# A change to a kernel

A Trainium2 kernel in raw Bass. Each change is traced through the code before it is run; then its result is given, and at the end why.

## The inputs

From the reference program:

~~~python
kernel_name = 'mk_perceiver_d1_seqx_r4_c975f2'
~~~

The reference program's inputs, by name, type and shape:

~~~text
x: float32 [1, 256, 256]
ctx_1024: float32 [1, 4096, 256]
L0_attn_w_attn: float32 [768, 256]
L0_attn_w_proj: float32 [256, 256]
L0_ffn_Wg: float32 [8, 256]
L0_ffn_W1: float32 [8, 512, 256]
L0_ffn_W2: float32 [8, 256, 512]
L0_ffn_W3: float32 [8, 512, 256]
~~~

## The kernel

This version passes the check below. Parts that the changes do not touch are left out, as marked.

~~~python
import math
from contextlib import ExitStack
import concourse.bass as bass
import concourse.mybir as mybir
FP32 = mybir.dt.float32
FP32R = mybir.dt.float32r
ALU = mybir.AluOpType
ACT = mybir.ActivationFunctionType
AX = mybir.AxisListType
P = 128
T, C, S = 256, 256, 4096
TB, KC = T // P, C // P
CH = 512
NCH = S // CH
NT = CH // P
NH, HD = 16, 16
HPT = P // HD
NO = NH // HPT
E, H, CAP = 8, 512, 32
KH = H // P
EG = E // 4
EPS = 1e-5
MASKED = -1e30
TAKEN = -3e38
SLOPES = [2.0 ** (-0.5 * (h + 1)) for h in range(NH)]
WARM_BEFORE_NORM_0 = 9
WARM_BEFORE_NORM_2 = 8
WARM_PER_ROUND = 4
S_TILES = [(i, b) for i in range(NCH - 3) for b in range(TB)] + [(i, b) for b in range(TB) for i in range(NCH - 3, NCH)]
P_TILES = [(0, 0), (1, 0)] + [t for i in range(2, NCH) for t in ((i, 0), (i - 2, 1))] + [(NCH - 2, 1), (NCH - 1, 1)]
S_AT = {t: n for n, t in enumerate(S_TILES)}
P_AT = {t: n for n, t in enumerate(P_TILES)}
SB, PB, KB = 4, 3, 5
POOL_V_LO = 3
NU = 3 * 4
def unit(n):
    rnd, r = divmod(n, 4)
    return (0, [(o, u) for o in range(NO) for u in range(2)], P, r) if rnd == 0 else \
        (1, [(rnd - 1, u) for u in range(2)], 2 * P, r)
ACT_COPIES = (3, 5, 7, 8)
DVE_COPIES = tuple(n for n in range(NU) if n not in ACT_COPIES)
def build(nc, x, ctx_t, ctx_v, w_qkv, w_proj, w_gate, w_up, w_down, out):
    es = ExitStack()
    with es:
        def sem(name):
            return es.enter_context(nc.semaphore(name))
        cursor = [(nc.sbuf_base + 63) // 64 * 64]
        def at(name, shape, offset, dtype=FP32):
            return nc.alloc_sbuf_tensor_at(name, shape, dtype, offset=offset)
        def region(size):
            first = cursor[0]
            cursor[0] += (size * 4 + 63) // 64 * 64
            return first
        def sb(name, shape, dtype=FP32):
            return at(name, shape, region(math.prod(shape[1:])), dtype)
        x_sb = sb("x_sb", [P, TB, C])
        wqkv_sb = sb("wqkv_sb", [P, KC, 3 * C])
        wproj_sb = sb("wproj_sb", [P, NO, C])
        wg_sb = sb("wg_sb", [P, KC, E])
        ident = sb("ident", [P, P])
        power = sb("power", [P, 1])
        headmask = sb("headmask", [P, HPT])
        qmask = sb("qmask", [P, 2])
        onespad = sb("onespad", [P, 3 * HD])
        slot_no = sb("slot_no", [P, CAP])
        ones_row = sb("ones_row", [E, T])
        stats = sb("stats", [P, TB, 6])
        meanvar = sb("meanvar", [P, TB, 2])
        vareps = sb("vareps", [P, TB])
        rstd = sb("rstd", [P, TB])
# ... lines 71 to 93 left out
        split_probs = region(2 * PB * CH)
# ... lines 95 to 100 left out
        def carve(name, shape, region_at):
            first = region_at[0]
            region_at[0] += (math.prod(shape[1:]) * 4 + 63) // 64 * 64
            return at(name, shape, first)
        k_T = carve("k_T", [P, NO, T], over_v)
        q_m = carve("q_m", [P, 2, NO, T], over_v)
        att = carve("att", [P, 4, 4 * P], over_v)
        att_T1 = carve("att_T1", [P, 2, 4, 4 * P], over_v)
        att_T = [att_T0[:, :, :], att_T1[:, 0], att_T1[:, 1]]
        assert over_v[0] <= room + NCH * NT * (C + 2) * 4
        room = region(NH * 3 * P)
        bias = at("bias", [P, NH, 3 * P], room)
        over_bias = [room]
        over_bias_end = cursor[0]
        y_T = sb("y_T", [P, NO, T])
        UW = 32 * NH // 2
        vpad = sb("vpad", [P, TB, 2 * (UW + HD)])
        v_slots = [vpad[:, b].rearrange("p (u n) -> p u n", u=2)[:, :, 0:UW].rearrange(
            "p u (m d) -> p u m d", d=32)[:, :, :, 0:HD] for b in range(TB)]
        nmax = sb("nmax", [P, NU, 4])
        r_T = at("r_T", [P, NO, T], split_probs + PB * CH * 4)
        over_v = [over_v_first]
        rel = sb("rel", [P, 3 * P])
        scores = carve("scores", [E, T], over_v)
        work = carve("work", [E, T], over_v)
        expd = carve("expd", [E, T], over_v)
        taken = carve("taken", [E, T], over_v)
# ... lines 128 to 142 left out
        assert over_bias[0] <= over_bias_end
        assert cursor[0] <= 229368, cursor[0]
        banks = [es.enter_context(nc.psum_tensor(f"bank{i}", [P, 512], FP32)) for i in range(8)]
        s_bank, t_bank, o_bank = banks[0:4], [banks[4], banks[5], banks[0]], banks[6:8]
        ln_ps = [banks[i][:, 0:C].rearrange("p (k t) -> p k t", k=KC) for i in (2, 7)]
        k_ps, q_ps = ([banks[i][:, 0:C].rearrange("p (m t) -> p m t", m=2) for i in pair] for pair in ((1, 4), (0, 5)))
        v_ps = [banks[i][:, 0:C] for i in (4, 7)]
        as_bank, at_bank = banks[0:4], banks[6:8]
        y_bank = [[banks[4], banks[5]], [banks[5], banks[4]]]
        proj_ps = [banks[4][:, C:2 * C], banks[3][:, 0:C]]
        router_ps = banks[0][0:E, 0:T]
        place_ps = [banks[1][:, 0:TB * E], banks[4][:, 0:TB * E]]
        xg_ps = [banks[3][:, 0:E * CAP], banks[2][:, 0:E * CAP]]
        scatter_ps = banks[0][:, :].rearrange("p (g b t) -> p g b t", g=EG, b=TB)
        up_ps = [[banks[4], banks[5]], [banks[6], banks[7]]]
        hT_ps = [banks[1], banks[0]]
        down_ps = [banks[2][:, 0:C], banks[3][:, 0:C]]
        moe_ps = [banks[4][:, 0:C], banks[5][:, 0:C]]
        x_loaded = sem("x_loaded")
        k_loaded = [sem(f"k_loaded{j}") for j in range(KB)]
# ... lines 163 to 169 left out
        const_step = sem("const_step")
        ident_ready = sem("ident_ready")
        power_ready = sem("power_ready")
        consts_ready = sem("consts_ready")
# ... lines 174 to 176 left out
        rstd_ready = sem("rstd_ready")
        xn_ready = sem("xn_ready")
# ... lines 179 to 193 left out
        p_hi_ready = sem("p_hi_ready")
        p_lo_ready = sem("p_lo_ready")
        values_ready = sem("values_ready")
        qkv_in_psum = sem("qkv_in_psum")
        q_ready = [sem(f"q_ready{b}") for b in range(TB)]
        k_ready = sem("k_ready")
        vpad_ready = sem("vpad_ready")
        rel_step = sem("rel_step")
        rel_ready = sem("rel_ready")
        bias_ready = sem("bias_ready")
        vzero_ready = sem("vzero_ready")
        ascores_ready = sem("ascores_ready")
        biased_ready = sem("biased_ready")
        aprobs_ready = sem("aprobs_ready")
        aprobsT_in_psum = sem("aprobsT_in_psum")
        copied_act = sem("copied_act")
        copied_dve = sem("copied_dve")
        y_in_psum = sem("y_in_psum")
        y_T_ready = sem("y_T_ready")
        proj_ready = sem("proj_ready")
        x_added = sem("x_added")
        router_in_psum = sem("router_in_psum")
        scores_kept = sem("scores_kept")
        round_ready = sem("round_ready")
        xn_hi_ready = sem("xn_hi_ready")
        xn_lo_ready = sem("xn_lo_ready")
        expd_ready = sem("expd_ready")
# ... lines 221 to 242 left out
        def wait_copied(eng, n):
            if n in ACT_COPIES:
                eng.wait_ge(copied_act, ACT_COPIES.index(n) + 1)
            else:
                eng.wait_ge(copied_dve, DVE_COPIES.index(n) + 1)
        block = es.enter_context(nc.Block())
        @block.sync
        def _(sync):
            sync.dma_start(x_sb[:, :, :], x).then_inc(x_loaded, 16)
            for i in range(KB):
                sync.dma_start(k_in[i][:, :, :], ctx_t[i]).then_inc(k_loaded[i], 16)
# ... lines 254 to 274 left out
        def _(pool):
            nc.gpsimd.memset(ident[:, :], 0.0).then_inc(const_step, 1)
            nc.gpsimd.memset(power[:, :], -0.5).then_inc(power_ready, 1)
            pool.wait_ge(const_step, 1)
            nc.gpsimd.affine_select(out=ident[:, :], in_=ident[:, :], compare_op=ALU.not_equal, fill=1.0, base=0,
                                    pattern=[[-1, P]], channel_multiplier=1).then_inc(ident_ready, 1)
            def rstd_of(n, b):
                pool.wait_ge(vareps_ready, TB * n + b + 1)
                nc.gpsimd.tensor_tensor(rstd[:, b:b + 1], vareps[:, b:b + 1], power[:, :],
                                        ALU.pow).then_inc(rstd_ready, 1)
            pool.wait_ge(power_ready, 1)
            for b in range(TB):
                rstd_of(0, b)
            nc.gpsimd.iota(rel[:, 0:2 * P], pattern=[[1, 2 * P]], base=-P, channel_multiplier=-1,
                           allow_small_or_imprecise_dtypes=True).then_inc(rel_step, 1)
            nc.gpsimd.iota(rel[:, 2 * P:], pattern=[[1, P]], base=0, channel_multiplier=-1,
                           allow_small_or_imprecise_dtypes=True).then_inc(rel_step, 1)
            pool.wait_ge(rel_step, 2)
            nc.gpsimd.affine_select(out=rel[:, 0:2 * P], in_=rel[:, 0:2 * P], compare_op=ALU.is_ge, fill=MASKED,
                                    base=P, pattern=[[-1, 2 * P]], channel_multiplier=1).then_inc(rel_ready, 1)
            nc.gpsimd.affine_select(out=rel[:, 2 * P:], in_=rel[:, 2 * P:], compare_op=ALU.is_ge, fill=MASKED,
                                    base=0, pattern=[[-1, P]], channel_multiplier=1).then_inc(rel_ready, 1)
            nc.gpsimd.memset(headmask[:, :], HD ** -0.5).then_inc(const_step, 1)
            nc.gpsimd.memset(ones_row[:, :], 1.0).then_inc(consts_ready, 1)
            nc.gpsimd.iota(slot_no[:, :], pattern=[[1, CAP]], base=1, channel_multiplier=0,
                           allow_small_or_imprecise_dtypes=True).then_inc(consts_ready, 1)
            pool.wait_ge(const_step, 2)
            nc.gpsimd.affine_select(out=headmask[:, :], in_=headmask[:, :], compare_op=ALU.is_ge, fill=0.0, base=0,
                                    pattern=[[-HD, HPT]], channel_multiplier=1).then_inc(const_step, 1)
            pool.wait_ge(const_step, 3)
            nc.gpsimd.affine_select(out=headmask[:, :], in_=headmask[:, :], compare_op=ALU.is_ge, fill=0.0,
                                    base=HD - 1, pattern=[[HD, HPT]],
                                    channel_multiplier=-1).then_inc(consts_ready, 1)
            nc.gpsimd.memset(vpad[:, :, :], 0.0).then_inc(vzero_ready, 1)
            nc.gpsimd.memset(onespad[:, :], 0.0).then_inc(const_step, 1)
            pool.wait_ge(const_step, 4)
            nc.gpsimd.memset(onespad[:, HD:2 * HD], 1.0).then_inc(consts_ready, 1)
            nc.gpsimd.memset(v_hi[:, :, :, C:C + 1].bitcast(FP32), 1.0).then_inc(v_ones_ready, 1)
            nc.gpsimd.memset(v_hi[:, :, :, C + 1:C + 2].bitcast(FP32), 0.0).then_inc(v_ones_ready, 1)
            def bias_heads(first, end):
                for h in range(first, end):
                    nc.gpsimd.tensor_scalar(bias[:, h], rel[:, :], SLOPES[h], None, ALU.mult).then_inc(bias_ready, 1)
            def split_v_hi(i):
                pool.wait_ge(v_loaded[i], 16)
                nc.gpsimd.tensor_copy(v_hi[:, i, :, 0:C], v_in[:, i]).then_inc(v_hi_ready, 1)
            def split_v_lo(i):
                pool.wait_ge(v_hi_ready, i + 1)
                for n in range(NT):
                    last = nc.gpsimd.tensor_tensor(v_lo[:, i, n], v_in[:, i, n], v_hi[:, i, n, 0:C].bitcast(FP32),
                                                   ALU.subtract)
                last.then_inc(v_lo_ready, 1)
            pool.wait_ge(rel_ready, 2)
            bias_heads(0, 2 * POOL_V_LO - 2)
            for i in range(POOL_V_LO):
# ... lines 329 to 336 left out
            for b in range(TB):
                rstd_of(2, b)
            pool.wait_ge(xn_hi_ready, 1)
            nc.gpsimd.tensor_tensor(xn_lo, xn[:, :, :], xn_hi.bitcast(FP32), ALU.subtract).then_inc(xn_lo_ready, 1)
            pool.wait_ge(onehot_ready, TB)
            pool.wait_ge(pw_ready, 1)
            nc.gpsimd.tensor_tensor(weighted[:, :, :].rearrange("p b (e j) -> p (b e) j", j=CAP),
                                    onehot.rearrange("p b (e j) -> p (b e) j", j=CAP).bitcast(FP32),
                                    pw[:, :].unsqueeze(2).to_broadcast([P, TB * E, CAP]),
                                    ALU.mult).then_inc(weighted_ready, 1)
        @block.vector
        def _(dve):
            steps = [0]
            def step(ins):
                steps[0] += 1
                ins.then_inc(dve_step, 1)
                dve.wait_ge(dve_step, steps[0])
            def norm_stats(b):
                step(nc.vector.bn_stats(stats[:, b], x_sb[:, b]))
                step(nc.vector.bn_aggr(meanvar[:, b], stats[:, b]))
                nc.vector.tensor_scalar(vareps[:, b:b + 1], meanvar[:, b, 1:2], EPS, None,
                                        ALU.add).then_inc(vareps_ready, 1)
            def norm_apply(n, b):
                dve.wait_ge(rstd_ready, TB * n + b + 1)
                nc.vector.tensor_scalar(xn[:, b], x_sb[:, b], meanvar[:, b, 0:1], rstd[:, b:b + 1], ALU.subtract,
                                        ALU.mult).then_inc(xn_ready, 1)
            dve.wait_ge(x_loaded, 16)
            for b in range(TB):
# ... lines 365 to 376 left out
            def split_k_lo(i):
                dve.wait_ge(k_hi_ready, i + 1)
                nc.vector.tensor_tensor(k_lo[i % KB][:, :, :], k_in[i % KB][:, :, :],
                                        k_hi[i % KB][:, :, :].bitcast(FP32),
                                        ALU.subtract).then_inc(k_lo_ready, 2)
            def split_v_lo(i):
                dve.wait_ge(v_lo_ready, i)
                dve.wait_ge(v_hi_ready, i + 1)
                nc.vector.tensor_tensor(v_lo[:, i], v_in[:, i], v_hi[:, i, :, 0:C].bitcast(FP32),
                                        ALU.subtract).then_inc(v_lo_ready, 1)
            def chunk_max(i, b):
                n = S_AT[i, b]
                dve.wait_ge(scores_kept_s, n + 1)
                nc.vector.tensor_reduce(chunkneg[:, b, i:i + 1], scores_sb[:, b, i], AX.X, ALU.max,
                                        negate=True).then_inc(chunkmax_ready, 1)
            def row_max(b):
                dve.wait_ge(chunkmax_ready, S_AT[NCH - 1, b] + 1)
                nc.vector.tensor_reduce(negmax[:, b:b + 1], chunkneg[:, b], AX.X, ALU.min).then_inc(negmax_ready, 1)
            def lo_of(i, b):
                h = P_AT[i, b]
                dve.wait_ge(p_hi_ready, h + 1)
                nc.vector.tensor_tensor(p_lo[:, h % PB].rearrange("p n q -> p (n q)"), t_bank[h % PB][:, :],
                                        p_hi[:, h % PB].rearrange("p n q -> p (n q)").bitcast(FP32),
                                        ALU.subtract).then_inc(p_lo_ready, 1)
            def add_attention(b):
                dve.wait_ge(values_ready, P_AT[NCH - 1, b] + 1)
                step(nc.vector.reciprocal(rdenom[:, b:b + 1], o_bank[b][:, C:C + 1]))
                step(nc.vector.scalar_tensor_tensor(x_sb[:, b], o_bank[b][:, 0:C], rdenom[:, b:b + 1], x_sb[:, b],
                                                    ALU.mult, ALU.add))
# ... lines 406 to 422 left out
            lo_of(*P_TILES[2])
            for i in range(POOL_V_LO, NCH):
                split_v_lo(i)
                for h in (2 * i - 3, 2 * i - 2):
                    lo_of(*P_TILES[h])
            lo_of(*P_TILES[TB * NCH - 3])
            dve.wait_ge(consts_ready, 4)
            nc.vector.tensor_reduce(qmask[:, :], headmask[:, :].rearrange("p (r u) -> p u r", u=2), AX.X,
                                    ALU.add).then_inc(qmask_ready, 1)
            lo_of(*P_TILES[TB * NCH - 2])
            add_attention(0)
            norm_stats(0)
            lo_of(*P_TILES[TB * NCH - 1])
            norm_apply(1, 0)
            add_attention(1)
            norm_stats(1)
            norm_apply(1, 1)
            def bias_unit(n):
                b, heads, keys, r = unit(n)
                dve.wait_ge(ascores_ready, n // 4 + 1)
                dve.wait_ge(bias_ready, NH)
                if n >= 4:
                    dve.wait_ge(aprobsT_in_psum, n - 3)
                at = (1 - b) * 2 * P
                for m, (o, u) in enumerate(heads):
                    last = nc.vector.tensor_tensor_reduce(
                        out=att[:, n % 4, m * keys:(m + 1) * keys], in0=as_bank[r][:, m * keys:(m + 1) * keys],
                        in1=bias[:, HPT * o + 2 * r + u, at:at + keys], scale=-1.0, scalar=-MASKED, op0=ALU.add,
                        op1=ALU.min, accum_out=nmax[:, n, m:m + 1])
                last.then_inc(biased_ready, 1)
            def copy_transposed(n):
                dve.wait_ge(aprobsT_in_psum, n + 1)
                nc.vector.tensor_copy(att_T[n // 4][:, n % 4], at_bank[n % 2][:, :]).then_inc(copied_dve, 1)
            def normalize_y(o, b):
                cols = slice(b * P, (b + 1) * P)
                dve.wait_ge(y_in_psum, TB * b + o + 1)
                step(nc.vector.reciprocal(r_T[:, o, cols], y_bank[b][o][:, P:2 * P]))
                nc.vector.tensor_tensor(y_T[:, o, cols], y_bank[b][o][:, 0:P], r_T[:, o, cols],
                                        ALU.mult).then_inc(y_T_ready, 1)
            def add_projected(b):
                dve.wait_ge(proj_ready, b + 1)
                nc.vector.tensor_tensor(x_sb[:, b], proj_ps[b], x_sb[:, b], ALU.add).then_inc(x_added, 1)
                dve.wait_ge(x_added, b + 1)
                norm_stats(b)
            for n in range(4):
                bias_unit(n)
            dve.wait_ge(qkv_in_psum, 5)
            dve.wait_ge(qmask_ready, 1)
            nc.vector.tensor_scalar(q_m[:, 0, :, P:2 * P], q_ps[1], qmask[:, 0:1], None, ALU.mult)
            nc.vector.tensor_scalar(q_m[:, 1, :, P:2 * P], q_ps[1], qmask[:, 1:2], None, ALU.mult).then_inc(q_ready[1], 1)
            copy_transposed(0)
            bias_unit(4)
            copy_transposed(1)
            bias_unit(5)
            copy_transposed(2)
            bias_unit(6)
            bias_unit(7)
            copy_transposed(4)
            normalize_y(0, 0)
            normalize_y(1, 0)
            bias_unit(8)
            bias_unit(9)
            copy_transposed(6)
            bias_unit(10)
            bias_unit(11)
            add_projected(0)
            copy_transposed(9)
            normalize_y(0, 1)
            copy_transposed(10)
            norm_apply(2, 0)
            copy_transposed(11)
            normalize_y(1, 1)
            add_projected(1)
            norm_apply(2, 1)
            dve.wait_ge(router_in_psum, 1)
            for r in range(CAP // 8):
                best = top[:, 8 * r:8 * r + 8]
                left = router_ps if r == 0 else work[:, :]
                step(nc.vector.max(best, left))
                if r == 0:
                    nc.vector.tensor_scalar(negtop[:, :], top[:, 0:1], -1.0, None, ALU.mult)
                nc.vector.match_replace(out=work[:, :], in_to_replace=best, in_values=left,
                                        imm_value=TAKEN).then_inc(round_ready, 1)
# ... lines 506 to 509 left out
            step(nc.vector.tensor_tensor_scan(place[:, 0], ones_row[:, :], taken[:, :], 0.0, ALU.mult, ALU.add))
            nc.vector.tensor_tensor(place[:, 0], place[:, 0], taken[:, :], ALU.mult).then_inc(place_ready, 1)
            dve.wait_ge(expd_ready, 1)
            nc.vector.tensor_tensor_reduce(out=expd[:, :], in0=expd[:, :], in1=taken[:, :], scale=1.0, scalar=0.0,
                                           op0=ALU.mult, op1=ALU.add, accum_out=wsum[:, :]).then_inc(wsum_ready, 1)
            dve.wait_ge(place_in_psum, 1)
            for b in range(TB):
# ... lines 517 to 521 left out
            step(nc.vector.reciprocal(wsum[:, :], wsum[:, :]))
            nc.vector.tensor_scalar(place[:, 1], expd[:, :], wsum[:, :], None, ALU.mult).then_inc(weight_ready, 1)
            dve.wait_ge(place_in_psum, 2)
            nc.vector.tensor_copy(pw[:, :], place_ps[1]).then_inc(pw_ready, 1)
            dve.wait_ge(xg_in_psum, 2)
            nc.vector.tensor_copy(xg_T[:, 1], xg_ps[1]).then_inc(xg1_ready, 1)
            for g in range(EG):
                dve.wait_ge(silu_ready, g + 1)
                dve.wait_ge(up_in_psum, g + 1)
                nc.vector.tensor_tensor(act[:, g], up_ps[g][1][:, :], act[:, g], ALU.mult).then_inc(act_ready, 1)
            for g in range(EG):
                dve.wait_ge(down_in_psum, g + 1)
                nc.vector.tensor_copy(y_e[:, g], down_ps[g]).then_inc(y_e_ready, 1)
            for b in range(TB):
                dve.wait_ge(moe_in_psum, b + 1)
                nc.vector.tensor_tensor(x_out[:, b], moe_ps[b], x_sb[:, b], ALU.add).then_inc(x_final, 1)
        @block.scalar
        def _(scalar):
            def norm_T(n, b):
                scalar.wait_ge(xnT_in_psum, TB * n + b + 1)
                nc.scalar.activation(xnT[:, :, b * P:(b + 1) * P], ln_ps[b], ACT.Copy).then_inc(xnT_ready, 1)
            def split_k_hi(i):
                scalar.wait_ge(k_loaded[i % KB], 16 * (i // KB + 1))
                nc.scalar.activation(k_hi[i % KB][:, :, :], k_in[i % KB][:, :, :], ACT.Copy).then_inc(k_hi_ready, 1)
            def keep_scores(i, b):
                n = S_AT[i, b]
                scalar.wait_ge(scores_in_psum, n + 1)
                nc.scalar.activation(scores_sb[:, b, i], s_bank[n % SB][:, :], ACT.Copy).then_inc(scores_kept_s, 1)
            def exps(i, b):
                scalar.wait_ge(negmax_ready, b + 1)
                scalar.wait_ge(scores_kept_s, S_AT[i, b] + 1)
                nc.scalar.activation(scores_sb[:, b, i], scores_sb[:, b, i], ACT.Exp,
                                     bias=negmax[:, b:b + 1]).then_inc(probs_ready, 1)
            def hi_of(i, b):
                h = P_AT[i, b]
                scalar.wait_ge(probsT_in_psum, h + 1)
                nc.scalar.activation(p_hi[:, h % PB].rearrange("p n q -> p (n q)"), t_bank[h % PB][:, :],
                                     ACT.Copy).then_inc(p_hi_ready, 1)
            split_k_hi(0)
            for b in range(TB):
                scalar.wait_ge(xnT_in_psum, b + 1)
                nc.scalar.activation(q_hi[:, :, b * P:(b + 1) * P], ln_ps[b], ACT.Copy).then_inc(q_hi_ready, 1)
            split_k_hi(1)
            for i in range(NCH - 3):
# ... lines 566 to 581 left out
            for h in range(2, TB * NCH):
                hi_of(*P_TILES[h])
                if h + 2 < TB * NCH:
                    exps(*P_TILES[h + 2])
            norm_T(1, 0)
            def copy_v(b):
                scalar.wait_ge(qkv_in_psum, 3 * b + 3)
                nc.scalar.activation(v_slots[b], v_ps[b].rearrange("p (u m d) -> p u m d", u=2, d=HD),
                                     ACT.Copy).then_inc(vpad_ready, 1)
            def copy_k(b):
                scalar.wait_ge(qkv_in_psum, 3 * b + 1)
                nc.scalar.activation(k_T[:, :, b * P:(b + 1) * P], k_ps[b], ACT.Copy).then_inc(k_ready, 1)
            def exp_unit(n):
                b, heads, keys, r = unit(n)
                scalar.wait_ge(biased_ready, n + 1)
                for m in range(len(heads)):
                    here = att[:, n % 4, m * keys:(m + 1) * keys]
                    last = nc.scalar.activation(here, here, ACT.Exp, bias=nmax[:, n, m:m + 1], scale=-1.0)
                last.then_inc(aprobs_ready, 1)
            def copy_transposed(n):
                scalar.wait_ge(aprobsT_in_psum, n + 1)
                nc.scalar.activation(att_T[n // 4][:, n % 4], at_bank[n % 2][:, :], ACT.Copy).then_inc(copied_act, 1)
            copy_k(0)
            scalar.wait_ge(qkv_in_psum, 2)
            scalar.wait_ge(qmask_ready, 1)
            nc.scalar.activation(q_m[:, 0, :, 0:P], q_ps[0], ACT.Copy, scale=qmask[:, 0:1])
            nc.scalar.activation(q_m[:, 1, :, 0:P], q_ps[0], ACT.Copy, scale=qmask[:, 1:2]).then_inc(q_ready[0], 1)
            scalar.wait_ge(vzero_ready, 1)
            copy_v(0)
            norm_T(1, 1)
            exp_unit(0)
            copy_k(1)
            exp_unit(1)
            copy_v(1)
            exp_unit(2)
            exp_unit(3)
            exp_unit(4)
            copy_transposed(3)
            exp_unit(5)
            exp_unit(6)
            copy_transposed(5)
            exp_unit(7)
            exp_unit(8)
            copy_transposed(7)
            exp_unit(9)
            copy_transposed(8)
            exp_unit(10)
            exp_unit(11)
            for b in range(TB):
                norm_T(2, b)
            scalar.wait_ge(xn_ready, 3 * TB)
            nc.scalar.activation(xn_hi, xn[:, :, :], ACT.Copy).then_inc(xn_hi_ready, 1)
            scalar.wait_ge(scores_kept, 1)
            nc.scalar.activation(expd[:, :], scores[:, :], ACT.Exp, bias=negtop[:, :]).then_inc(expd_ready, 1)
            scalar.wait_ge(xg_in_psum, 1)
            nc.scalar.activation(xg_T[:, 0], xg_ps[0], ACT.Copy).then_inc(xg0_ready, 1)
            def silu(g):
                scalar.wait_ge(gate_in_psum, g + 1)
                nc.scalar.activation(act[:, g], up_ps[g][0][:, :], ACT.Silu).then_inc(silu_ready, 1)
            def copy_hidden(g):
                scalar.wait_ge(hT_in_psum, g + 1)
                nc.scalar.activation(h_T[:, g].rearrange("p k n -> p (k n)"), hT_ps[g][:, :],
                                     ACT.Copy).then_inc(hT_ready, 1)
            silu(0)
            silu(1)
            copy_hidden(0)
            scalar.wait_ge(scatter_in_psum, 1)
            nc.scalar.activation(scatter[:, :, :, :], scatter_ps, ACT.Copy).then_inc(scatter_ready, 1)
            copy_hidden(1)
        @block.tensor
        def _(pe):
            def norm_T(n, b):
                pe.wait_ge(xn_ready, TB * n + b + 1)
                for k in range(KC):
                    last = nc.tensor.transpose(ln_ps[b][:, k], xn[:, b, k * P:(k + 1) * P], ident[:, :])
                last.then_inc(xnT_in_psum, 1)
            def keep_warm(bank, times):
                for _ in range(times):
                    nc.tensor.matmul(bank[:, 0:P], ident[:, :], ident[:, :], start=True, stop=True)
# ... lines 661 to 683 left out
            def transpose_of(i, b):
                h = P_AT[i, b]
                pe.wait_ge(probs_ready, h + 1)
                if h >= PB:
                    pe.wait_ge(p_lo_ready, h - PB + 1)
                for n in range(NT):
                    last = nc.tensor.transpose(t_bank[h % PB][:, n * P:(n + 1) * P],
                                               scores_sb[:, b, i, n * P:(n + 1) * P], ident[:, :])
                last.then_inc(probsT_in_psum, 1)
            def values_of(i, b):
                h = P_AT[i, b]
                pe.wait_ge(p_lo_ready, h + 1)
                pe.wait_ge(v_lo_ready, i + 1)
                hi, lo = o_bank[b][:, 0:C + 2], o_bank[b][:, 0:C]
                for n in range(NT):
                    nc.tensor.matmul(hi, p_hi[:, h % PB, n], v_hi[:, i, n], start=(i == 0 and n == 0), stop=False)
                    nc.tensor.matmul(lo, p_hi[:, h % PB, n], v_lo[:, i, n], start=False, stop=False)
                    last = nc.tensor.matmul(hi, p_lo[:, h % PB, n], v_hi[:, i, n], start=False,
                                            stop=(i == NCH - 1 and n == NT - 1))
                last.then_inc(values_ready, 1)
# ... lines 704 to 722 left out
            pe.wait_ge(p_lo_ready, TB * NCH)
            def scores_round(rnd):
                b = min(rnd, 1)
                pe.wait_ge(k_ready, b + 1)
                pe.wait_ge(q_ready[b], 1)
                if rnd:
                    pe.wait_ge(biased_ready, 4 * rnd)
                _, heads, keys, _ = unit(4 * rnd)
                for m, (o, u) in enumerate(heads):
                    for r in range(4):
                        rows = slice(32 * r, 32 * r + 32)
                        last = nc.tensor.matmul(as_bank[r][:, m * keys:(m + 1) * keys],
                                                q_m[rows, u, o, b * P:(b + 1) * P], k_T[rows, o, 0:keys],
                                                start=True, stop=True)
                last.then_inc(ascores_ready, 1)
            def values(b):
                for k in range(KC):
                    last = nc.tensor.matmul(v_ps[b], xnT[:, k, b * P:(b + 1) * P], wqkv_sb[:, k, 2 * C:3 * C],
                                            start=(k == 0), stop=(k == KC - 1))
                last.then_inc(qkv_in_psum, 1)
            def keys_and_queries(b):
                pe.wait_ge(xnT_ready, b + 1)
                cols = slice(b * P, (b + 1) * P)
                for which, ps in ((1, k_ps), (0, q_ps)):
                    if b and which:
                        pe.wait_ge(vpad_ready, 1)
                    for m in range(2):
                        for k in range(KC):
                            at = which * C + m * P
                            last = nc.tensor.matmul(ps[b][:, m], wqkv_sb[:, k, at:at + P], xnT[:, k, cols],
                                                    start=(k == 0), stop=(k == KC - 1))
                    last.then_inc(qkv_in_psum, 1)
            def transpose_unit(n):
                pe.wait_ge(aprobs_ready, n + 1)
                if n == 1:
                    pe.wait_ge(vpad_ready, 2)
                if n >= 2:
                    wait_copied(pe, n - 2)
                for m in range(4):
                    last = nc.tensor.transpose(at_bank[n % 2][:, m * P:(m + 1) * P], att[:, n % 4, m * P:(m + 1) * P],
                                               ident[:, :])
                last.then_inc(aprobsT_in_psum, 1)
            def values_of_heads(o, b):
                at_T = att_T[b * (1 + o)]
                steps = [(k, u) for k in range(b + 1) for u in range(2)]
                def probs_of(j, u, k):
                    m = 2 * (j % 2) + k if b else 2 * o + j % 2
                    return at_T[:, 2 * u + j // 2, m * P:(m + 1) * P]
                for part in range(2):
                    for k, u in steps:
                        for j in range(4):
                            first = u * UW + 32 * (4 * o + j)
                            weights = onespad[:, HD - u * HD:HD - u * HD + 32] if part else vpad[:, k, first:first + 32]
                            last = nc.tensor.matmul(y_bank[b][o][32 * j:32 * j + 32, part * P:(part + 1) * P], weights,
                                                    probs_of(j, u, k),
                                                    start=((k, u) == steps[0]), stop=((k, u) == steps[-1]))
                last.then_inc(y_in_psum, 1)
            def project(b):
                for o in range(NO):
                    pe.wait_ge(y_T_ready, TB * b + o + 1)
                    last = nc.tensor.matmul(proj_ps[b], y_T[:, o, b * P:(b + 1) * P], wproj_sb[:, o],
                                            start=(o == 0), stop=(o == NO - 1))
                last.then_inc(proj_ready, 1)
            keys_and_queries(0)
            values(0)
            scores_round(0)
            norm_T(1, 1)
            keys_and_queries(1)
            transpose_unit(0)
            values(1)
            scores_round(1)
            for n in range(1, 5):
                transpose_unit(n)
            pe.wait_ge(consts_ready, 4)
            for n in range(4):
                wait_copied(pe, n)
            for o in range(NO):
                values_of_heads(o, 0)
            transpose_unit(5)
            scores_round(2)
            transpose_unit(6)
            transpose_unit(7)
            pe.wait_ge(wproj_loaded, 16)
            project(0)
            transpose_unit(8)
            for n in range(4, 8):
                wait_copied(pe, n)
            values_of_heads(0, 1)
            for n in range(9, NU):
                transpose_unit(n)
            for n in range(8, NU):
                wait_copied(pe, n)
            pe.wait_ge(x_added, 1)
            values_of_heads(1, 1)
            norm_T(2, 0)
            project(1)
            keep_warm(banks[6], WARM_BEFORE_NORM_2)
            norm_T(2, 1)
            pe.wait_ge(wg_loaded, 16)
            for b in range(TB):
                pe.wait_ge(xnT_ready, TB + b + 1)
                cols = slice(b * P, (b + 1) * P)
                for k in range(KC):
                    last = nc.tensor.matmul(router_ps[:, cols], wg_sb[:, k], xnT[:, k, cols], start=(k == 0),
                                            stop=(k == KC - 1))
            last.then_inc(router_in_psum, 1)
            def place_T(a):
                for b in range(TB):
                    last = nc.tensor.transpose(place_ps[a][:, b * E:(b + 1) * E], place[:, a, b * P:(b + 1) * P],
                                               ident[0:E, 0:E])
                last.then_inc(place_in_psum, 1)
# ... lines 834 to 854 left out
            def up(g, w, ready):
                for k in range(KC):
                    for j in range(4):
                        e = 4 * g + j
                        last = nc.tensor.matmul(up_ps[g][w][32 * j:32 * j + 32, :], xg_T[:, k, e * CAP:(e + 1) * CAP],
                                                wup_of[g][:, j, w, k], start=(k == 0), stop=(k == KC - 1))
                last.then_inc(ready, 1)
            def hidden_T(g):
                pe.wait_ge(act_ready, g + 1)
                for k in range(KH):
                    last = nc.tensor.transpose(hT_ps[g][:, k * P:(k + 1) * P], act[:, g, k * P:(k + 1) * P],
                                               ident[:, :])
                last.then_inc(hT_in_psum, 1)
            def down(g):
                pe.wait_ge(hT_ready, g + 1)
                for k in range(KH):
                    for j in range(4):
                        last = nc.tensor.matmul(down_ps[g][32 * j:32 * j + 32, :], h_T[:, g, k, 32 * j:32 * j + 32],
                                                wdn_sb[:, 4 * g + j, k], start=(k == 0), stop=(k == KH - 1))
                last.then_inc(down_in_psum, 1)
            def back_to_tokens(g):
                pe.wait_ge(y_e_ready, g + 1)
                for b in range(TB):
                    last = nc.tensor.matmul(moe_ps[b], scatter[:, g, b], y_e[:, g], start=(g == 0),
                                            stop=(g == EG - 1))
                    if g == EG - 1:
                        last.then_inc(moe_in_psum, 1)
# ... lines 882 to 901 left out
def kernel(x, ctx_1024, L0_attn_w_attn, L0_attn_w_proj, L0_ffn_Wg, L0_ffn_W1, L0_ffn_W2, L0_ffn_W3):
# ... lines 903 to 905 left out
    def rows(a, n):
        return a.reshape(n, P, -1).transpose(1, 0, 2)
# ... lines 908 to 925 left out
    aps = [nc.dram_tensor(k, a.shape, mybir.dt.from_np(a.dtype), kind="ExternalInput").ap()
           for k, a in arrays.items()]
    aps.append(nc.dram_tensor("x_out_dram", (P, TB, C), FP32, kind="ExternalOutput").ap())
# ... lines 929 to 932 left out
~~~

## The check

Each version is built for the chip and then run in the instruction-level simulator with its race detector on. The run must end, and the outputs must be finite and agree with the reference within bounds. A version can fail by a data race, a semaphore race, a deadlock, NaN or inf, wrong values, a read of memory that it has not written, or a refusal by the build. The simulator fills memory that was never written with NaN and refuses most reads of bytes that still belong to an earlier tile. The race detector takes semaphore waits and drains, with what follows from them, as order. Queue order serves between TensorE's matmuls and transposes, except in the row-tile case below; on another engine it does not order a compute instruction's write after an earlier compute instruction's read, whatever the distance. It also counts as data races, when nothing orders them, two engines on one PSUM bank and 32-partition quadrant, reads included; two matmuls from different row tiles of one tiling mode into one bank and quadrant; and two Pool instructions in which different Q7 cores both read or both write the same 16 partitions, the cores being counted from each operand's start partition. A wait on an engine's compute instruction covers its earlier compute instructions. Most reads of SBUF or PSUM bytes last written under another tensor's name are refused, padding included.

## Change 1, to the kernel above

~~~diff
--- before.py
+++ after.py
@@ -37,7 +37,7 @@
     rnd, r = divmod(n, 4)
     return (0, [(o, u) for o in range(NO) for u in range(2)], P, r) if rnd == 0 else \
         (1, [(rnd - 1, u) for u in range(2)], 2 * P, r)
-ACT_COPIES = (3, 5, 7, 8)
+ACT_COPIES = (2, 3, 5, 7)
 DVE_COPIES = tuple(n for n in range(NU) if n not in ACT_COPIES)
 def build(nc, x, ctx_t, ctx_v, w_qkv, w_proj, w_gate, w_up, w_down, out):
     es = ExitStack()
@@ -61,7 +61,6 @@
         power = sb("power", [P, 1])
         headmask = sb("headmask", [P, HPT])
         qmask = sb("qmask", [P, 2])
-        onespad = sb("onespad", [P, 3 * HD])
         slot_no = sb("slot_no", [P, CAP])
         ones_row = sb("ones_row", [E, T])
         stats = sb("stats", [P, TB, 6])
@@ -113,12 +112,10 @@
         over_bias = [room]
         over_bias_end = cursor[0]
         y_T = sb("y_T", [P, NO, T])
-        UW = 32 * NH // 2
-        vpad = sb("vpad", [P, TB, 2 * (UW + HD)])
-        v_slots = [vpad[:, b].rearrange("p (u n) -> p u n", u=2)[:, :, 0:UW].rearrange(
-            "p u (m d) -> p u m d", d=32)[:, :, :, 0:HD] for b in range(TB)]
+        v_one = sb("v_one", [P, TB, NH, HD + 1])
         nmax = sb("nmax", [P, NU, 4])
-        r_T = at("r_T", [P, NO, T], split_probs + PB * CH * 4)
+        rsum = sb("rsum", [P, TB, NH])
+        y_n = at("y_n", [P, TB, C], split_probs + PB * CH * 4)
         over_v = [over_v_first]
         rel = sb("rel", [P, 3 * P])
         scores = carve("scores", [E, T], over_v)
@@ -146,10 +143,11 @@
         s_bank, t_bank, o_bank = banks[0:4], [banks[4], banks[5], banks[0]], banks[6:8]
         ln_ps = [banks[i][:, 0:C].rearrange("p (k t) -> p k t", k=KC) for i in (2, 7)]
         k_ps, q_ps = ([banks[i][:, 0:C].rearrange("p (m t) -> p m t", m=2) for i in pair] for pair in ((1, 4), (0, 5)))
-        v_ps = [banks[i][:, 0:C] for i in (4, 7)]
+        v_ps = [banks[4][:, 0:C], banks[5][:, C:2 * C]]
         as_bank, at_bank = banks[0:4], banks[6:8]
-        y_bank = [[banks[4], banks[5]], [banks[5], banks[4]]]
-        proj_ps = [banks[4][:, C:2 * C], banks[3][:, 0:C]]
+        y_ps = [banks[i][:, 0:NH * (HD + 1)].rearrange("p (s d) -> p s d", d=HD + 1) for i in (4, 5)]
+        yT_ps = [banks[i][:, 0:C].rearrange("p (o t) -> p o t", o=NO) for i in (4, 5)]
+        proj_ps = [banks[i][:, C:2 * C] for i in (4, 5)]
         router_ps = banks[0][0:E, 0:T]
         place_ps = [banks[1][:, 0:TB * E], banks[4][:, 0:TB * E]]
         xg_ps = [banks[3][:, 0:E * CAP], banks[2][:, 0:E * CAP]]
@@ -197,11 +195,11 @@
         qkv_in_psum = sem("qkv_in_psum")
         q_ready = [sem(f"q_ready{b}") for b in range(TB)]
         k_ready = sem("k_ready")
-        vpad_ready = sem("vpad_ready")
+        v_one_ready = sem("v_one_ready")
         rel_step = sem("rel_step")
         rel_ready = sem("rel_ready")
         bias_ready = sem("bias_ready")
-        vzero_ready = sem("vzero_ready")
+        ones_ready = sem("ones_ready")
         ascores_ready = sem("ascores_ready")
         biased_ready = sem("biased_ready")
         aprobs_ready = sem("aprobs_ready")
@@ -209,9 +207,10 @@
         copied_act = sem("copied_act")
         copied_dve = sem("copied_dve")
         y_in_psum = sem("y_in_psum")
+        y_n_ready = sem("y_n_ready")
+        yT_in_psum = sem("yT_in_psum")
         y_T_ready = sem("y_T_ready")
         proj_ready = sem("proj_ready")
-        x_added = sem("x_added")
         router_in_psum = sem("router_in_psum")
         scores_kept = sem("scores_kept")
         round_ready = sem("round_ready")
@@ -305,10 +304,7 @@
             nc.gpsimd.affine_select(out=headmask[:, :], in_=headmask[:, :], compare_op=ALU.is_ge, fill=0.0,
                                     base=HD - 1, pattern=[[HD, HPT]],
                                     channel_multiplier=-1).then_inc(consts_ready, 1)
-            nc.gpsimd.memset(vpad[:, :, :], 0.0).then_inc(vzero_ready, 1)
-            nc.gpsimd.memset(onespad[:, :], 0.0).then_inc(const_step, 1)
-            pool.wait_ge(const_step, 4)
-            nc.gpsimd.memset(onespad[:, HD:2 * HD], 1.0).then_inc(consts_ready, 1)
+            nc.gpsimd.memset(v_one[:, :, :, :], 1.0).then_inc(ones_ready, 1)
             nc.gpsimd.memset(v_hi[:, :, :, C:C + 1].bitcast(FP32), 1.0).then_inc(v_ones_ready, 1)
             nc.gpsimd.memset(v_hi[:, :, :, C + 1:C + 2].bitcast(FP32), 0.0).then_inc(v_ones_ready, 1)
             def bias_heads(first, end):
@@ -426,7 +422,7 @@
                 for h in (2 * i - 3, 2 * i - 2):
                     lo_of(*P_TILES[h])
             lo_of(*P_TILES[TB * NCH - 3])
-            dve.wait_ge(consts_ready, 4)
+            dve.wait_ge(consts_ready, 3)
             nc.vector.tensor_reduce(qmask[:, :], headmask[:, :].rearrange("p (r u) -> p u r", u=2), AX.X,
                                     ALU.add).then_inc(qmask_ready, 1)
             lo_of(*P_TILES[TB * NCH - 2])
@@ -453,46 +449,46 @@
             def copy_transposed(n):
                 dve.wait_ge(aprobsT_in_psum, n + 1)
                 nc.vector.tensor_copy(att_T[n // 4][:, n % 4], at_bank[n % 2][:, :]).then_inc(copied_dve, 1)
-            def normalize_y(o, b):
-                cols = slice(b * P, (b + 1) * P)
-                dve.wait_ge(y_in_psum, TB * b + o + 1)
-                step(nc.vector.reciprocal(r_T[:, o, cols], y_bank[b][o][:, P:2 * P]))
-                nc.vector.tensor_tensor(y_T[:, o, cols], y_bank[b][o][:, 0:P], r_T[:, o, cols],
-                                        ALU.mult).then_inc(y_T_ready, 1)
+            def normalize_y(b):
+                dve.wait_ge(y_in_psum, b + 1)
+                step(nc.vector.reciprocal(rsum[:, b], y_ps[b][:, :, HD]))
+                nc.vector.tensor_tensor(y_n[:, b].rearrange("p (s d) -> p s d", d=HD), y_ps[b][:, :, 0:HD],
+                                        rsum[:, b].unsqueeze(2).to_broadcast([P, NH, HD]),
+                                        ALU.mult).then_inc(y_n_ready, 1)
             def add_projected(b):
                 dve.wait_ge(proj_ready, b + 1)
-                nc.vector.tensor_tensor(x_sb[:, b], proj_ps[b], x_sb[:, b], ALU.add).then_inc(x_added, 1)
-                dve.wait_ge(x_added, b + 1)
+                step(nc.vector.tensor_tensor(x_sb[:, b], proj_ps[b], x_sb[:, b], ALU.add))
                 norm_stats(b)
-            for n in range(4):
-                bias_unit(n)
-            dve.wait_ge(qkv_in_psum, 5)
+            bias_unit(0)
+            bias_unit(1)
+            dve.wait_ge(qkv_in_psum, 4)
             dve.wait_ge(qmask_ready, 1)
             nc.vector.tensor_scalar(q_m[:, 0, :, P:2 * P], q_ps[1], qmask[:, 0:1], None, ALU.mult)
             nc.vector.tensor_scalar(q_m[:, 1, :, P:2 * P], q_ps[1], qmask[:, 1:2], None, ALU.mult).then_inc(q_ready[1], 1)
+            bias_unit(2)
+            bias_unit(3)
             copy_transposed(0)
             bias_unit(4)
             copy_transposed(1)
             bias_unit(5)
-            copy_transposed(2)
             bias_unit(6)
             bias_unit(7)
             copy_transposed(4)
-            normalize_y(0, 0)
-            normalize_y(1, 0)
+            normalize_y(0)
             bias_unit(8)
             bias_unit(9)
             copy_transposed(6)
             bias_unit(10)
             bias_unit(11)
             add_projected(0)
+            copy_transposed(8)
             copy_transposed(9)
-            normalize_y(0, 1)
+            norm_apply(2, 0)
             copy_transposed(10)
-            norm_apply(2, 0)
             copy_transposed(11)
-            normalize_y(1, 1)
+            normalize_y(1)
             add_projected(1)
+            norm_apply(2, 1)
             norm_apply(2, 1)
             dve.wait_ge(router_in_psum, 1)
             for r in range(CAP // 8):
@@ -586,10 +582,10 @@
             norm_T(1, 0)
             def copy_v(b):
                 scalar.wait_ge(qkv_in_psum, 3 * b + 3)
-                nc.scalar.activation(v_slots[b], v_ps[b].rearrange("p (u m d) -> p u m d", u=2, d=HD),
-                                     ACT.Copy).then_inc(vpad_ready, 1)
+                nc.scalar.activation(v_one[:, b, :, 0:HD], v_ps[b].rearrange("p (m d) -> p m d", d=HD),
+                                     ACT.Copy).then_inc(v_one_ready, 1)
             def copy_k(b):
-                scalar.wait_ge(qkv_in_psum, 3 * b + 1)
+                scalar.wait_ge(qkv_in_psum, 3 * b + 2)
                 nc.scalar.activation(k_T[:, :, b * P:(b + 1) * P], k_ps[b], ACT.Copy).then_inc(k_ready, 1)
             def exp_unit(n):
                 b, heads, keys, r = unit(n)
@@ -601,34 +597,39 @@
             def copy_transposed(n):
                 scalar.wait_ge(aprobsT_in_psum, n + 1)
                 nc.scalar.activation(att_T[n // 4][:, n % 4], at_bank[n % 2][:, :], ACT.Copy).then_inc(copied_act, 1)
-            copy_k(0)
-            scalar.wait_ge(qkv_in_psum, 2)
+            def copy_y_T(b):
+                scalar.wait_ge(yT_in_psum, b + 1)
+                nc.scalar.activation(y_T[:, :, b * P:(b + 1) * P], yT_ps[b], ACT.Copy).then_inc(y_T_ready, 1)
+            scalar.wait_ge(qkv_in_psum, 1)
             scalar.wait_ge(qmask_ready, 1)
             nc.scalar.activation(q_m[:, 0, :, 0:P], q_ps[0], ACT.Copy, scale=qmask[:, 0:1])
             nc.scalar.activation(q_m[:, 1, :, 0:P], q_ps[0], ACT.Copy, scale=qmask[:, 1:2]).then_inc(q_ready[0], 1)
-            scalar.wait_ge(vzero_ready, 1)
+            copy_k(0)
+            scalar.wait_ge(ones_ready, 1)
             copy_v(0)
             norm_T(1, 1)
             exp_unit(0)
             copy_k(1)
             exp_unit(1)
-            copy_v(1)
             exp_unit(2)
             exp_unit(3)
+            copy_transposed(2)
+            copy_v(1)
             exp_unit(4)
             copy_transposed(3)
             exp_unit(5)
             exp_unit(6)
             copy_transposed(5)
             exp_unit(7)
+            copy_y_T(0)
             exp_unit(8)
             copy_transposed(7)
             exp_unit(9)
-            copy_transposed(8)
             exp_unit(10)
             exp_unit(11)
-            for b in range(TB):
-                norm_T(2, b)
+            norm_T(2, 0)
+            copy_y_T(1)
+            norm_T(2, 1)
             scalar.wait_ge(xn_ready, 3 * TB)
             nc.scalar.activation(xn_hi, xn[:, :, :], ACT.Copy).then_inc(xn_hi_ready, 1)
             scalar.wait_ge(scores_kept, 1)
@@ -743,9 +744,9 @@
             def keys_and_queries(b):
                 pe.wait_ge(xnT_ready, b + 1)
                 cols = slice(b * P, (b + 1) * P)
-                for which, ps in ((1, k_ps), (0, q_ps)):
+                for which, ps in ((0, q_ps), (1, k_ps)):
                     if b and which:
-                        pe.wait_ge(vpad_ready, 1)
+                        pe.wait_ge(v_one_ready, 1)
                     for m in range(2):
                         for k in range(KC):
                             at = which * C + m * P
@@ -754,32 +755,33 @@
                     last.then_inc(qkv_in_psum, 1)
             def transpose_unit(n):
                 pe.wait_ge(aprobs_ready, n + 1)
-                if n == 1:
-                    pe.wait_ge(vpad_ready, 2)
                 if n >= 2:
                     wait_copied(pe, n - 2)
                 for m in range(4):
                     last = nc.tensor.transpose(at_bank[n % 2][:, m * P:(m + 1) * P], att[:, n % 4, m * P:(m + 1) * P],
                                                ident[:, :])
                 last.then_inc(aprobsT_in_psum, 1)
-            def values_of_heads(o, b):
-                at_T = att_T[b * (1 + o)]
-                steps = [(k, u) for k in range(b + 1) for u in range(2)]
-                def probs_of(j, u, k):
-                    m = 2 * (j % 2) + k if b else 2 * o + j % 2
-                    return at_T[:, 2 * u + j // 2, m * P:(m + 1) * P]
-                for part in range(2):
-                    for k, u in steps:
-                        for j in range(4):
-                            first = u * UW + 32 * (4 * o + j)
-                            weights = onespad[:, HD - u * HD:HD - u * HD + 32] if part else vpad[:, k, first:first + 32]
-                            last = nc.tensor.matmul(y_bank[b][o][32 * j:32 * j + 32, part * P:(part + 1) * P], weights,
-                                                    probs_of(j, u, k),
-                                                    start=((k, u) == steps[0]), stop=((k, u) == steps[-1]))
-                last.then_inc(y_in_psum, 1)
+            def values_of_unit(n):
+                b, heads, keys, r = unit(n)
+                wait_copied(pe, n)
+                pe.wait_ge(v_one_ready, b + 1)
+                for m, (o, u) in enumerate(heads):
+                    half, j = divmod(2 * r + u, 4)
+                    column, slot = HPT * half + 4 * o + j, HPT * o + 2 * j + half
+                    for k in range(b + 1):
+                        block = (b + 1) * m + k
+                        last = nc.tensor.matmul(y_ps[b][:, slot], att_T[n // 4][:, r, block * P:(block + 1) * P],
+                                                v_one[:, k, column], start=(k == 0), stop=(k == b))
+                if n in (3, NU - 1):
+                    last.then_inc(y_in_psum, 1)
+            def transpose_y(b):
+                pe.wait_ge(y_n_ready, b + 1)
+                for o in range(NO):
+                    last = nc.tensor.transpose(yT_ps[b][:, o], y_n[:, b, o * P:(o + 1) * P], ident[:, :])
+                last.then_inc(yT_in_psum, 1)
             def project(b):
+                pe.wait_ge(y_T_ready, b + 1)
                 for o in range(NO):
-                    pe.wait_ge(y_T_ready, TB * b + o + 1)
                     last = nc.tensor.matmul(proj_ps[b], y_T[:, o, b * P:(b + 1) * P], wproj_sb[:, o],
                                             start=(o == 0), stop=(o == NO - 1))
                 last.then_inc(proj_ready, 1)
@@ -789,32 +791,32 @@
             norm_T(1, 1)
             keys_and_queries(1)
             transpose_unit(0)
+            scores_round(1)
+            transpose_unit(1)
+            transpose_unit(2)
             values(1)
-            scores_round(1)
-            for n in range(1, 5):
-                transpose_unit(n)
-            pe.wait_ge(consts_ready, 4)
-            for n in range(4):
-                wait_copied(pe, n)
-            for o in range(NO):
-                values_of_heads(o, 0)
+            values_of_unit(0)
+            values_of_unit(1)
+            transpose_unit(3)
+            values_of_unit(2)
+            transpose_unit(4)
+            values_of_unit(3)
+            scores_round(2)
             transpose_unit(5)
-            scores_round(2)
+            values_of_unit(4)
             transpose_unit(6)
+            values_of_unit(5)
+            transpose_y(0)
             transpose_unit(7)
+            values_of_unit(6)
             pe.wait_ge(wproj_loaded, 16)
             project(0)
-            transpose_unit(8)
-            for n in range(4, 8):
-                wait_copied(pe, n)
-            values_of_heads(0, 1)
-            for n in range(9, NU):
+            for n in range(8, NU):
                 transpose_unit(n)
-            for n in range(8, NU):
-                wait_copied(pe, n)
-            pe.wait_ge(x_added, 1)
-            values_of_heads(1, 1)
+                values_of_unit(n - 1)
+            values_of_unit(NU - 1)
             norm_T(2, 0)
+            transpose_y(1)
             project(1)
             keep_warm(banks[6], WARM_BEFORE_NORM_2)
             norm_T(2, 1)
~~~

### Trace

1. Diff, in order.
 - `ACT_COPIES` becomes (2,3,5,7), so the DVE copies are 0,1,4,6,8,9,10,11.
 - `onespad` and `vpad` go; `v_one` [P,2,16,17], `rsum` and `y_n` come, with `y_n` at `r_T`'s offset.
 - PSUM: `v_ps` on banks 4 and 5 (upper half), `y_ps` and `yT_ps` on the low columns of 4 and 5, `proj_ps` on their columns 256:512.
 - Semaphores: `v_one_ready`, `ones_ready`, `y_n_ready`, `yT_in_psum` come; `x_added` goes.
 - Pool: one memset of `v_one` replaces three memsets. The `consts_ready` total falls to 3.
 - DVE: new `normalize_y`, `add_projected` using `step`, a reordered program, and `norm_apply(2, 1)` added above the existing one.
 - ACT: `copy_v`, `copy_k` (3b+2), `copy_y_T`, reordered program.
 - PE: q before k, `values_of_unit`, `transpose_y`, a new interleaving.

2. Space and new names. `v_one` takes 2·16·17·4 = 2176 bytes against 2·544·4 = 4352 for `vpad`, so SBUF use does not grow there. `y_n` is 2·256·4 = 2048 bytes, the size of `r_T`. Its offset is the second half of `split_probs`, the half after the first PB·CH floats. Its earlier occupant was read by `values_of`; DVE writes `y_n` only after `add_attention`, which waits `values_ready` for the last chunk of each b. The new occupant is written whole by `normalize_y` before `transpose_y` reads it. The 17th column of `v_one` comes from the Pool memset; ACT waits `ones_ready` 1 before `copy_v(0)`, and PE waits `v_one_ready`, which follows it.

3. Counts. `qkv_in_psum` now runs q0=1, k0=2, v0=3, q1=4, k1=5, v1=6. ACT waits 1 for q, 3b+2 for k and 3b+3 for v; DVE waits 4 for `q_ps[1]`. All agree. Printed `consts_ready` increments are ones_row, slot_no and headmask, hence 3, the value DVE now waits for. ACT copies in the order 2,3,5,7 and DVE in 0,1,4,6,8,9,10,11, matching the indices in `wait_copied`.

4. Do banks 4 and 5 collide? `v_ps[0]` (bank 4) is copied before `k_ps[1]` is written there: PE waits `v_one_ready` 1. `k_ps[1]` is evacuated before `values_of_unit(0)`, because `scores_round(1)` waits `k_ready` 2. In bank 5, `q_ps[1]` is read by DVE before `values(1)`: the same `scores_round(1)` waits `q_ready[1]`. `values_of_unit(4)` waits `v_one_ready` 2, after the ACT read of bank 5. `y_ps` reaches column 271 and overlaps `proj_ps` at 256, but `transpose_y` waits `y_n_ready`, so DVE is done; `project` waits `y_T_ready`, so ACT is done. These are ordered.

5. Other banks. `transpose_unit(1)` no longer waits `vpad_ready` 2. That wait protected `v_ps[1]` in bank 7, now moved. Bank 7's other reader, ACT's `norm_T(1, 1)`, is covered by `xnT_ready` 2 in `keys_and_queries(1)`. `scores_round(1)` waits `biased_ready` 4 and `scores_round(2)` waits 8. `norm_T(2, 0)` on bank 2 follows `aprobs_ready` 12, hence the DVE reads of unit 10.

6. Accumulation. In `values_of_unit`, b=0 has one matmul per slot with start and stop. For b=1, k=0 and k=1 are issued back to back. A later slot's start clears the bank's bits but not data, as the Trainium skill's PSUM page states; each finished slot keeps its sum. No group is open across another's start.

7. Head mapping. The old code used r = 2u+j//2, head u = j%2, V column 8u+4o+j, and output partitions 32j+16u. The new one uses divmod(2r+u,4) = (half,j), column 8·half+4o+j and slot 8o+2j+half. For r=3, u=1, o=1: half=1, j=3, column 15, slot 15. The old layout gives the same. The attention block is m for b=0 and 2m+k for b=1, as before.

8. Deadlock? PE: t0 (`transpose_unit(0)`) needs exp 0; `scores_round(1)` needs bias 0–3, which need q1 and nothing later. t1, t2, `values(1)`, then units 0 and 1 need DVE copies 0 and 1, which sit before bias 5; bias 4 needs transpose 0 and bias 5 needs transpose 1. t3 needs exp 3. ACT then does copy 2 and `copy_v(1)`, which needs `values(1)`, issued after t2 and before t3. t4 needs exp 4. Copy 3 follows. `scores_round(2)` needs bias 7, which needs transpose 3. Middle: t5 needs exp 5 and copy 3; unit 4 needs DVE copy 4; t6 needs exp 6; unit 5 needs ACT copy 5; t7 needs exp 7. `copy_y_T(0)` follows exp 7 and `transpose_y(0)` precedes t7. End: t8 needs exp 8 and copy 6; copy 8 follows `add_projected(0)`, whose `project(0)` precedes t8. t11 needs copy 9. Copy 10 follows `norm_apply(2, 0)`, fed by Pool. ACT's `norm_T(2, 0)` and `copy_y_T(1)` match PE's order. No cycle appears.

9. DVE tail. The code after the change reads `add_projected(1)`, `norm_apply(2, 1)`, `norm_apply(2, 1)`. Each call waits `rstd_ready >= TB * 2 + 1 + 1` = 6, then writes `xn[:, b]` for b=1 and increments `xn_ready`. By the pattern of norm_apply(n, b), the first call raises it to 6 and the second to 7. Does anything hold the second write behind the readers of the first?

10. Readers of `xn[:, 1]`. PE `norm_T(2, 1)`: `pe.wait_ge(xn_ready, TB * n + b + 1)` is 6, met by the first call; it then transposes `xn[:, 1, ...]`. ACT: `scalar.wait_ge(xn_ready, 3 * TB)` is 6, then it reads all of `xn` into `xn_hi`. The second call waits only on `rstd_ready` 6, already met, and on no PE or ACT semaphore. So its write of `xn[:, 1]` is unordered with the PE transposes, and with the ACT read also. No reader waits for 7. The rewritten values are equal, since `x_sb`, `meanvar` and `rstd` are unchanged, so numbers stay right; the accesses still race.

11. Could the extra increment matter as a semaphore fault? Both increments come from one in-order engine; the waits at 6 are met by the sixth. No printed wait on `xn_ready` exceeds 6, and DVE's next wait is for `router_in_psum`. The surplus is harmless on its own, and it cannot strand anyone.

12. Weighing. Parts of the kernel are left out (lines 661–683, 834–854 and others), but the deciding lines are printed. The attention rewrite holds in banks, counts, mapping and progress. The one fault is the doubled `norm_apply(2, 1)`: a DVE write of `xn[:, 1]` with no order against PE's transposes of the same bytes, on every schedule. The forecast is a data race reported there.

Verdict before the run: it fails with a data race (chance of passing: 3 in 100).

### Result

The version failed with a data race.

~~~text
RaceCondition: Single-core race (core 0)
WRITE(xn_63) without proper synchronization with prior op WRITE(xn_63) which is DVE instruction #159, but this WRITE is only synchronized with DVE instructions through #158.
Prior Instruction I-511 : DVE TensorScalarPtr wait:S[rstd_ready]>=6 out=[dt.float32@xn_63_set+256:[[512, 128], [1, 256]]] in=[dt.float32@x_sb_49_set+256:[[512, 128], [1, 256]], dt.float32@meanvar_60_set+2:[[4, 128], [1, 1]], dt.float32@rstd_62_set+1:[[2, 128], [1, 1]]] op0=AluOpType.subtract reverse0=False op1=AluOpType.mult reverse1=False apply_transpose=False is_tensor_scalar_addr=False is_scalar_tensor_tensor=False is_tensor_tensor_scan=False negate_second_output=False  update:S[xn_ready]++1
Current Instruction I-513 : DVE TensorScalarPtr wait:S[rstd_ready]>=6 out=[dt.float32@xn_63_set+256:[[512, 128], [1, 256]]] in=[dt.float32@x_sb_49_set+256:[[512, 128], [1, 256]], dt.float32@meanvar_60_set+2:[[4, 128], [1, 1]], dt.float32@rstd_62_set+1:[[2, 128], [1, 1]]] op0=AluOpType.subtract reverse0=False op1=AluOpType.mult reverse1=False apply_transpose=False is_tensor_scalar_addr=False is_scalar_tensor_tensor=False is_tensor_tensor_scan=False negate_second_output=False  update:S[xn_ready]++1
~~~

## Trying a fix

Steps 9 and 10 found the doubled `norm_apply(2, 1)`. I-511 and I-513 are its two calls, both waiting `rstd_ready` 6; DVE instruction #159 is the first. The message pairs write with write, not the readers step 10 named. The added call must go.

~~~diff
--- before.py
+++ after.py
@@ -490,5 +490,4 @@
             add_projected(1)
             norm_apply(2, 1)
-            norm_apply(2, 1)
             dve.wait_ge(router_in_psum, 1)
             for r in range(CAP // 8):
~~~

One write of `xn[:, 1]` remains, and both later readers wait for it: `xn_ready` ends at 6, which `norm_T(2, 1)` and the `xn_hi` copy require. Space is unchanged. The remaining risk is a second fault behind the first, for example a left-out wait on the lowered `consts_ready` total. The printed bank reuse, copy counts and engine orders agree, so a pass is likely. Chance of passing: 93 in 100.

The patched version passed the check.

The run confirms that dropping the second call clears the reported race, and no other fault showed; the patched version was not run on a chip. The patch cures the fault and gives up nothing of the rewrite. Two phrases in the forecast need a limit: "One write of `xn[:, 1]` remains" holds for the last norm alone, as `norm_apply(1, 1)` writes it too, and "both later readers" omits Pool's `xn_lo` subtraction, which waits `xn_hi_ready`.

## Why change 1 failed

The deciding rule comes from the message: program order alone did not serve as order between two DVE writes of one range. The check's own text takes semaphore waits and drains, with what follows from them, as order, and lets queue order serve between TensorE's matmuls and transposes, except in the row-tile case; for another engine it spells out the lack of order for a write after an earlier read. Before the change one call stood here, and the `step` waits in `norm_stats` lay between it and `norm_apply(1, 1)`.

On a chip, likely only the checker objects: nothing printed between the calls changes `x_sb`, `meanvar` or `rstd`, so both writes carry equal values. Not run.

The trace in hindsight. Step 9 decided it, by finding the two equal calls and the wait of 6. It asked only whether "anything hold the second write behind the readers of the first", and so passed over the first write itself. Step 12 is right that the write has "no order against PE's transposes" but it named those transposes as the other side of the race, where the message names the first write. The reader races of step 10 follow from the printed waits but were not reported; its list also leaves out Pool's read for `xn_lo`. Step 2 rested on left-out lines for the earlier occupant of `y_n`'s bytes. The patched version has every other part of change 1, so it settles the doubts of steps 2 to 8 for the simulator.

To carry over. When a change reorders calls on one engine, look for a call left twice: check the second write against the readers of the first and, except where TensorE's queue order serves, against the first write itself, for a semaphore wait or a drain that orders the two.
